# A change to a kernel

A Trainium2 kernel in Tile for eight cores. Each change is traced through the code before it is run; then its result is given, and at the end why.

## The reference

~~~python
import numpy as np
import jax
import jax.numpy as jnp
def _softmax(x, axis=-1):
    return jax.nn.softmax(x, axis=axis)
def _gelu(x):
    return jax.nn.gelu(x, approximate=True)
def _silu(x):
    return jax.nn.silu(x)
def _sigmoid(x):
    return jax.nn.sigmoid(x)
def _layernorm(x, axis=-1, eps=1e-05):
    m = jnp.mean(x, axis=axis, keepdims=True)
    v = jnp.var(x, axis=axis, keepdims=True)
    return (x - m) / jnp.sqrt(v + eps)
def _scatter_add(tgt, idx, src, axis=0):
    return tgt.at[idx].add(src)
def _segment_sum(src, seg, n):
    return jax.ops.segment_sum(src, seg, n)
kernel_name = 'mk_macaron_d1_jaxref_r8_9f22a4'
def setup_float32(seed: int=0):
    np.random.seed(seed)
    _w = jnp.asarray
    def _L0_attn_setup():
        import jax, jax.numpy as jnp
        import numpy as np
        N_HEAD = 32
        ROPE_BASE = 10000.0
        def _rope_cos_sin(T, n_elem, dtype):
            theta = 1.0 / ROPE_BASE ** (jnp.arange(0, n_elem, 2, dtype=dtype) / n_elem)
            seq_idx = jnp.arange(T, dtype=dtype)
            idx_theta = jnp.outer(seq_idx, theta)
            idx_theta2 = jnp.concatenate([idx_theta, idx_theta], axis=-1)
            return (jnp.cos(idx_theta2), jnp.sin(idx_theta2))
        def _apply_rope(x, cos, sin):
            d2 = x.shape[-1] // 2
            rot = jnp.concatenate([-x[..., d2:], x[..., :d2]], axis=-1)
            return x * cos + rot * sin
        key = jax.random.key(0)
        k1, k2, k3, k4 = jax.random.split(key, 4)
        B, T, C = (1, 256, 512)
        s_in = 1.0 / np.sqrt(C)
        return {'x': jax.random.normal(k1, (B, T, C), jnp.float32), 'w_attn': jax.random.normal(k2, (3 * C, C), jnp.float32) * s_in, 'w_proj': jax.random.normal(k3, (C, C), jnp.float32) * s_in, 'adapter_wte': jax.random.normal(k4, (10, C), jnp.float32), 'gating': jnp.ones((1,), jnp.float32)}
    _L0_attn_in = _L0_attn_setup()
    def _L0_ffn_setup():
        import jax, jax.numpy as jnp
        import numpy as np
        HIDDEN = 512
        INTER = 1376
        def _ternary_quantize(w):
            scale = jnp.mean(jnp.abs(w))
            return jnp.clip(jnp.round(w / scale), -1.0, 1.0) * scale
        key = jax.random.key(0)
        kx, kg, ku, kd = jax.random.split(key, 4)
        x = jax.random.normal(kx, (2, 256, HIDDEN), dtype=jnp.float32)
        w_gate = _ternary_quantize(jax.random.normal(kg, (INTER, HIDDEN), dtype=jnp.float32) * 0.02)
        w_up = _ternary_quantize(jax.random.normal(ku, (INTER, HIDDEN), dtype=jnp.float32) * 0.02)
        w_down = _ternary_quantize(jax.random.normal(kd, (HIDDEN, INTER), dtype=jnp.float32) * 0.02)
        return {'x': x, 'w_gate': w_gate, 'w_up': w_up, 'w_down': w_down}
    _L0_ffn_in = _L0_ffn_setup()
    _d = {'L0_attn_x': _L0_attn_in['x'], 'L0_attn_w_attn': _L0_attn_in['w_attn'], 'L0_attn_w_proj': _L0_attn_in['w_proj'], 'L0_attn_adapter_wte': _L0_attn_in['adapter_wte'], 'L0_attn_gating': _L0_attn_in['gating'], 'L0_ffn_w_gate': _L0_ffn_in['w_gate'], 'L0_ffn_w_up': _L0_ffn_in['w_up'], 'L0_ffn_w_down': _L0_ffn_in['w_down']}
    _x0 = _d['L0_attn_x']
    _d['L0_attn_x'] = jax.random.normal(jax.random.fold_in(jax.random.key(0), 1), (4, 512, 512), dtype=_x0.dtype)
    del _x0
    return _d
def reference_float32(L0_attn_x, L0_attn_w_attn, L0_attn_w_proj, L0_attn_adapter_wte, L0_attn_gating, L0_ffn_w_gate, L0_ffn_w_up, L0_ffn_w_down):
    def _L0_attn_ref(x, w_attn, w_proj, adapter_wte, gating):
        import jax, jax.numpy as jnp
        import numpy as np
        N_HEAD = 32
        ROPE_BASE = 10000.0
        def _rope_cos_sin(T, n_elem, dtype):
            theta = 1.0 / ROPE_BASE ** (jnp.arange(0, n_elem, 2, dtype=dtype) / n_elem)
            seq_idx = jnp.arange(T, dtype=dtype)
            idx_theta = jnp.outer(seq_idx, theta)
            idx_theta2 = jnp.concatenate([idx_theta, idx_theta], axis=-1)
            return (jnp.cos(idx_theta2), jnp.sin(idx_theta2))
        def _apply_rope(x, cos, sin):
            d2 = x.shape[-1] // 2
            rot = jnp.concatenate([-x[..., d2:], x[..., :d2]], axis=-1)
            return x * cos + rot * sin
        B, T, C = x.shape
        H = N_HEAD
        hd = C // H
        qkv = jnp.einsum('btc,oc->bto', x, w_attn)
        q, k, v = jnp.split(qkv, 3, axis=-1)
        q = q.reshape(B, T, H, hd).transpose(0, 2, 1, 3)
        k = k.reshape(B, T, H, hd).transpose(0, 2, 1, 3)
        v = v.reshape(B, T, H, hd).transpose(0, 2, 1, 3)
        cos, sin = _rope_cos_sin(T, hd, x.dtype)
        q = _apply_rope(q, cos, sin)
        k = _apply_rope(k, cos, sin)
        scores = jnp.einsum('bhqd,bhkd->bhqk', q, k) / jnp.sqrt(jnp.asarray(hd, x.dtype))
        causal = jnp.tril(jnp.ones((T, T), bool))
        scores = jnp.where(causal, scores, jnp.asarray(-jnp.inf, x.dtype))
        attn = jax.nn.softmax(scores, axis=-1)
        y = jnp.einsum('bhqk,bhkd->bhqd', attn, v)
        aT = adapter_wte.shape[0]
        prefix = adapter_wte[None]
        aqkv = jnp.einsum('btc,oc->bto', prefix, w_attn)
        _, ak, av = jnp.split(aqkv, 3, axis=-1)
        ak = ak.reshape(1, aT, H, hd).transpose(0, 2, 1, 3)
        av = av.reshape(1, aT, H, hd).transpose(0, 2, 1, 3)
        ascores = jnp.einsum('bhqd,xhkd->bhqk', q, ak) / jnp.sqrt(jnp.asarray(C, x.dtype))
        ascores = gating[0] * jax.nn.softmax(ascores.astype(jnp.float32), axis=-1).astype(q.dtype)
        y = y + jnp.einsum('bhqk,xhkd->bhqd', ascores, av)
        y = y.transpose(0, 2, 1, 3).reshape(B, T, C)
        return jnp.einsum('btc,oc->bto', y, w_proj)
    def _L0_ffn_ref(x, w_gate, w_up, w_down):
        import jax, jax.numpy as jnp
        import numpy as np
        HIDDEN = 512
        INTER = 1376
        def _ternary_quantize(w):
            scale = jnp.mean(jnp.abs(w))
            return jnp.clip(jnp.round(w / scale), -1.0, 1.0) * scale
        xf = x.astype(jnp.float32) / 128.0
        gate = jnp.einsum('bsh,ih->bsi', xf, w_gate)
        up = jnp.einsum('bsh,ih->bsi', xf, w_up)
        inter = jax.nn.silu(gate) * up
        inter_q = jnp.trunc(jnp.clip(inter * 128.0, -128.0, 127.0)).astype(jnp.int8)
        down = jnp.einsum('bsi,hi->bsh', inter_q.astype(jnp.float32), w_down)
        out = jnp.trunc(jnp.clip(down * 128.0, -128.0, 127.0)).astype(jnp.int8)
        return out
    x = L0_attn_x
    x = x + 0.5 * _L0_ffn_ref(_layernorm(x, axis=-1), L0_ffn_w_gate, L0_ffn_w_up, L0_ffn_w_down)
    x = x + _L0_attn_ref(_layernorm(x, axis=-1), L0_attn_w_attn, L0_attn_w_proj, L0_attn_adapter_wte, L0_attn_gating)
    x = x + 0.5 * _L0_ffn_ref(_layernorm(x, axis=-1), L0_ffn_w_gate, L0_ffn_w_up, L0_ffn_w_down)
    return x
_drawn_inputs = setup_float32
def setup_float32(seed=0):
    import zlib
    import numpy as np
    out = dict(_drawn_inputs(seed))
    spreads = {}
    factors = {}
    for name, (base, spread) in spreads.items():
        noise = np.random.default_rng([zlib.crc32(name.encode()), seed]).standard_normal(out[name].shape)
        drawn = base * np.exp(spread * noise) if base else spread * noise
        out[name] = jnp.asarray(drawn.astype(out[name].dtype))
    for name, factor in factors.items():
        out[name] = (out[name] * factor).astype(out[name].dtype)
    return out
def setup_inputs():
    return {k: jnp.asarray(v).astype(jnp.bfloat16) for k, v in setup_float32(0).items()}
def reference(**inputs):
    out = reference_float32(**{k: v.astype(jnp.float32) for k, v in inputs.items()})
    return jax.tree.map(lambda v: v.astype(jnp.bfloat16), out)
~~~

## The kernel

This version passes the check below.

~~~python
import numpy as np
import ml_dtypes
import concourse.bass as bass
import concourse.tile as tile
from concourse import mybir
from concourse.libnrt import (
    PhysicalAddress,
    get_dma_mask_from_physical,
    logical_to_physical_core_id,
)
BF = mybir.dt.bfloat16
F32 = mybir.dt.float32
I8 = mybir.dt.int8
ALU = mybir.AluOpType
AF = mybir.ActivationFunctionType
AX = mybir.AxisListType
LIMIT = 16.0 * 64.0**2
HF = 0.5 - 2.0**-17
I_TILES = [i * 128 for i in range(8)] + [992, 1120, 1248]
def input_shard_spec():
    return {"L0_attn_x": (("core_a", "core_b"), None, None)}
def _consts():
    ident = np.eye(128)
    r = np.arange(128)
    rot = r[:, None] == (r[None, :] ^ 8)
    mav = (r[:, None] // 16) == (r[None, :] // 16)
    tri = r[None, :] >= r[:, None]
    sel = np.zeros((128, 128))
    for a in range(10):
        sel[a, a::16] = 1
    par = np.stack([(r // 16) % 2 == 0, (r // 16) % 2 == 1], 1)
    ones = np.zeros((128, 2, 32))
    ones[:, 0, 0:16] = 1
    ones[:, 1, 16:32] = 1
    theta = 1.0 / 10000.0 ** (np.arange(0, 16, 2, dtype=np.float32) / np.float32(16))
    ang = np.outer(np.arange(512, dtype=np.float32), theta.astype(np.float32)).astype(np.float32)
    ang = np.concatenate([ang, ang], -1)
    cos, sin = np.cos(ang).T, np.sin(ang).T
    sgn = np.where(np.arange(16) < 8, -1.0, 1.0)[:, None]
    low = np.where(r[None, :] <= r[:, None], 3e38, -3e38)
    blk = r[:, None] // 16 == np.arange(32)[None, :]
    parts = [
        ident, rot, np.tile(cos, (8, 1)), np.tile(sin * sgn, (8, 1)), mav, tri, sel, par, ones.reshape(128, 64), low, blk
    ]
    names = ["ident", "rot", "cos", "sin", "mav", "tri", "sel", "par", "ones", "low", "blk"]
    offs, o = {}, 0
    for n, p in zip(names, parts):
        offs[n] = (o, o + p.shape[1])
        o += p.shape[1]
    return np.concatenate([p.astype(np.float32) for p in parts], 1).astype(ml_dtypes.bfloat16), offs
def kernel(tc, ins, outs):
    nc = tc.nc
    x, w_attn, w_proj = ins["L0_attn_x"], ins["L0_attn_w_attn"], ins["L0_attn_w_proj"]
    adapter, gating = ins["L0_attn_adapter_wte"], ins["L0_attn_gating"]
    w_gate, w_up, w_down = ins["L0_ffn_w_gate"], ins["L0_ffn_w_up"], ins["L0_ffn_w_down"]
    out = outs[0]
    cdata, coff = _consts()
    cdram = nc.inline_tensor(cdata, name="cdata")
    from contextlib import ExitStack
    with ExitStack() as es:
        P = es.enter_context(tc.sbuf_pool(name="persist", bufs=1))
        W = es.enter_context(tc.sbuf_pool(name="work", bufs=2))
        PR = es.enter_context(tc.sbuf_pool(name="probs", bufs=8))
        ordered = {
            mybir.EngineType.PE,
            mybir.EngineType.Activation,
            mybir.EngineType.DVE,
            mybir.EngineType.Pool,
            mybir.EngineType.SP,
        }
        pT = es.enter_context(tc.psum_pool(name="pT", bufs=2))
        pS = es.enter_context(tc.psum_pool(name="pS", bufs=2))
        pC = es.enter_context(tc.psum_pool(name="pC", bufs=2))
        def T(shape, dt=BF, name=None):
            return P.tile(shape, dt, name=name)
        xn_in = [T([128, 2, 4, 128], name=f"xn_in{p}") for p in range(2)]
        y_in = [T([128, 2, 2, 128], name=f"y_in{p}") for p in range(2)]
        every = [T([128, 8, 512], name=f"every{p}") for p in range(2)]
        part1 = ExitStack()
        part1.enter_context(tc.manual_schedule(engines=ordered))
        consts = T([128, cdata.shape[1]], name="consts")
        cid = coff["rot"][0]
        def C(n, rows=128):
            a, b = coff[n]
            return consts[0:rows, a:b]
        ident = C("ident")
        wrm = T([128, 512], name="wrm")
        nc.vector.memset(wrm[:], 0.0)
        neghalf = T([128, 1], F32, name="neghalf")
        nc.vector.memset(neghalf[:], -0.5)
        euler = T([128, 1], F32, name="euler")
        nc.vector.memset(euler[:], 2.718281828459045)
        onesf = T([128, 128], name="onesf")
        nc.vector.memset(onesf[:], 1.0)
        nhf = T([128, 1], F32, name="nhf")
        nc.vector.memset(nhf[:], -HF)
        dummy = T([1, 1], F32, name="dummy")
        ha = nc.scalar.partition_id() % 2
        xt = T([128, 2, 512], name="xt")
        for p in range(2):
            nc.scalar.dma_start(out=xt[:, p, :], in_=x[0, bass.ds(ha * 128 + p * 256, 128), :])
        nc.scalar.dma_start(out=consts[:, 0:cid], in_=cdram[:, 0:cid])
        nc.scalar.activation(out=dummy[:], in_=neghalf[0:1, :], func=AF.Silu)
        wgT = T([128, 4, 1376], name="wgT")
        wuT = T([128, 4, 1376], name="wuT")
        wdT = T([128, 11, 512], name="wdT")
        def load_gu(i0, i1):
            for w, t in ((w_gate, wgT), (w_up, wuT)):
                nc.sync.dma_start_transpose(out=t[:, :, i0:i1], in_=w[i0:i1, :])
        def load_d(a, n):
            i0 = I_TILES[a]
            nc.sync.dma_start_transpose(out=wdT[:, a : a + n, :], in_=w_down[:, i0 : i0 + n * 128])
        load_gu(0, 256)
        load_gu(256, 512)
        load_gu(512, 1024)
        load_d(0, 4)
        load_gu(1024, 1376)
        load_d(4, 4)
        load_d(8, 3)
        hs = nc.sync.partition_id() % 2
        waT = T([128, 3, 4, 256], name="waT")
        wvT = waT[:, 2]
        for w in (1, 0, 2):
            nc.sync.dma_start_transpose(out=waT[:, w], in_=w_attn[bass.ds(hs * 256 + w * 512, 256), :])
        nc.sync.dma_start(out=consts[:, cid:], in_=cdram[:, cid:])
        ad = T([10, 512], name="ad")
        nc.sync.dma_start(out=ad[:], in_=adapter[:, :])
        gt = T([128, 1], name="gt")
        nc.sync.dma_start(out=gt[:], in_=gating.rearrange("(a b) -> a b", a=1).broadcast_to([128, 1]))
        wp = T([128, 4, 512], name="wp")
        nc.sync.dma_start(out=wp[:], in_=w_proj.rearrange("(b p) c -> p b c", p=128))
        def layernorm_T(src, dst, src2=None, evac=nc.vector.tensor_copy):
            st = W.tile([128, 6], F32, name="st")
            mv = W.tile([128, 2], F32, name="mv")
            rs = W.tile([128, 1], F32, name="rs")
            xn = W.tile([128, 512], BF, name="xn")
            nc.vector.bn_stats(out=st[:], in_=src)
            nc.vector.bn_aggr(out=mv[:], in_=st[:])
            nc.vector.tensor_scalar(rs[:], mv[:, 1:2], 1e-5, None, op0=ALU.add)
            nc.gpsimd.tensor_tensor(out=rs[:], in0=rs[:], in1=neghalf[:], op=ALU.pow)
            yield
            nc.vector.tensor_scalar(xn[:], src if src2 is None else src2, mv[:, 0:1], rs[:], op0=ALU.subtract, op1=ALU.mult)
            ps = pT.tile([128, 4, 128], BF, name="ptx", tag="pT")
            for k in range(4):
                nc.tensor.transpose(ps[:, k, :], xn[:, k * 128 : k * 128 + 128], ident)
            yield
            evac(out=dst, in_=ps[:])
        def run(*gens):
            gens = list(gens)
            while gens:
                for g in list(gens):
                    if next(g, StopIteration) is StopIteration:
                        gens.remove(g)
        def ffn_mm(its, xnT, nt, pool, cols=None):
            ps = pool.tile([128, len(its), 2, nt], F32, name="gu", tag="pS" if pool is pS else "pT")
            for c in cols or (slice(0, nt),):
                for a, it in enumerate(its):
                    i0 = I_TILES[it]
                    for w, wt in enumerate((wgT, wuT)):
                        for k in range(4):
                            nc.tensor.matmul(
                                ps[:, a, w, c],
                                lhsT=wt[:, k, i0 : i0 + 128],
                                rhs=xnT(k, c),
                                start=k == 0,
                                stop=k == 3,
                            )
            return ps
        def ffn_act(ps, its, nt):
            q = len(its)
            shp = [128, q, nt]
            nm = f"{q * nt}"
            s = W.tile(shp, F32, name="silu", tag="silu" + nm)
            v = W.tile(shp, F32, name="vv", tag="vv" + nm)
            c = W.tile(shp, F32, name="clip", tag="clip" + nm)
            w8 = W.tile(shp, I8, name="w8", tag="w8" + nm)
            g, u = ps[:, :, 0, :], ps[:, :, 1, :]
            nc.scalar.activation(out=s[:], in_=g, func=AF.Silu, scale=1.0 / 128)
            nc.vector.tensor_tensor(out=v[:], in0=s[:], in1=u, op=ALU.mult)
            nc.vector.tensor_scalar(c[:], v[:], -HF, 0.0, op0=ALU.add, op1=ALU.max)
            nc.vector.scalar_tensor_tensor(out=w8[:], in0=v[:], scalar=HF, in1=c[:], op0=ALU.add, op1=ALU.min)
            return w8
        def ffn_body(groups, mm, nt, iq, down):
            w8s = []
            for i in range(len(groups) + 2):
                if i < len(groups):
                    w8s.append(ffn_act(mm(i), groups[i], nt))
                if 1 <= i <= len(groups):
                    its = groups[i - 1]
                    nc.scalar.mul(out=iq[:, its[0] : its[0] + len(its), :], in_=w8s[i - 1][:], mul=128.0)
                if i >= 2:
                    down(groups[i - 2])
                yield
        def ffn_out(ps, resid, dst, half=None, n=512):
            c = W.tile([128, n], F32, name="clip2", tag=f"clip2{n}")
            w8 = W.tile([128, n], I8, name="w82", tag=f"w82{n}")
            nc.scalar.activation(out=c[:], in_=ps, func=AF.Relu, bias=nhf[:], scale=1.0)
            nc.vector.scalar_tensor_tensor(out=w8[:], in0=ps, scalar=HF, in1=c[:], op0=ALU.add, op1=ALU.min)
            yield
            nc.vector.scalar_tensor_tensor(out=dst, in0=w8[:], scalar=0.5, in1=resid, op0=ALU.mult, op1=ALU.add)
            if half is not None:
                yield
                nc.scalar.mul(out=half, in_=w8[:], mul=0.5)
        IT_PAIRS = [[0, 1], [2, 3], [4, 5], [6, 7], [8, 9], [10]]
        warm = pS.tile([128, 512], F32, name="warm", tag="pS")
        for i in range(12):
            nc.tensor.matmul(warm[:], lhsT=wrm[:, 0:128], rhs=wrm[:], start=True, stop=True)
        xnT1 = T([128, 4, 2, 128], name="xnT1")
        run(*[layernorm_T(xt[:, p, :], xnT1[:, :, p, :]) for p in range(2)])
        nc.gpsimd.memset(every[0][:].bitcast(F32), 0.0)
        nc.gpsimd.memset(every[1][:].bitcast(F32), 0.0)
        vz = T([128, 4, 8, 96], name="vz")
        nc.gpsimd.memset(vz[:].bitcast(F32), 0.0)
        pa = [T([128, 32, 16], name=f"pa{p}") for p in range(2)]
        for p in range(2):
            nc.gpsimd.memset(pa[p][:].bitcast(F32), 0.0)
        nc.gpsimd.memset(wdT[0:32, 8, :], 0.0)
        iq1 = [T([128, 11, 128], name=f"iq1{t}") for t in range(2)]
        x1 = T([128, 2, 512], F32, name="x1")
        acc = [pC.tile([128, 512], F32, name=f"down{t}", tag="pC") for t in range(2)]
        w8s, pools = {}, [0]
        def M(t, i):
            pools[0] += 1
            pool = pS if pools[0] % 2 else pT
            w8s[t, i] = ffn_mm(IT_PAIRS[i], lambda k, c: xnT1[:, k, t, c], 128, pool)
        def A(t, i):
            w8s[t, i] = ffn_act(w8s[t, i], IT_PAIRS[i], 128)
        def U(t, i):
            M(t, i)
            A(t, i)
        def V(t, i):
            its = IT_PAIRS[i]
            nc.scalar.mul(out=iq1[t][:, its[0] : its[0] + len(its), :], in_=w8s.pop((t, i))[:], mul=128.0)
        def D(t, *pairs):
            for i in pairs:
                for it in IT_PAIRS[i]:
                    nc.tensor.matmul(
                        acc[t][:], lhsT=iq1[t][:, it, :], rhs=wdT[:, it, :], start=it == 0, stop=it == 10
                    )
        U(0, 0), U(0, 1), V(0, 0), U(1, 0), V(0, 1), U(1, 1), V(1, 0), U(0, 2), V(1, 1), U(0, 3), V(0, 2)
        D(0, 0, 1), U(1, 2), V(0, 3), U(0, 4), V(1, 2), U(0, 5), V(0, 4), U(1, 3), V(0, 5)
        D(0, 2, 3), U(1, 4), V(1, 3), D(0, 4, 5)
        def me(arm):
            lg = arm.logical
            base = lg - lg % 8
            phys = lambda r: logical_to_physical_core_id(base + r, arm.node_id_4, trn_type="TRN2")
            return lg % 8, phys
        def masks(ps, pds):
            taken, res = 0, []
            per = 16 // len(pds)
            for pd in pds:
                free = get_dma_mask_from_physical(ps, pd) & ~taken
                mine = [e for e in range(16) if free >> e & 1][:per]
                assert len(mine) == per, (ps, pd, free)
                m = sum(1 << e for e in mine)
                taken |= m
                res.append(m)
            return res
        def transfer(src, dst, pd, mask, sem):
            pa = PhysicalAddress.from_phys(pd)
            return bass.RemoteDMATransfer(
                dma_engine_mask=mask,
                srcs=[src],
                dsts=[bass.Dst(dst, rid=pa.rid, pnc=pa.pnc, write_sem=sem)],
            )
        def pair_send(parts, sem, acquire):
            for arm in tc.SwitchCoreId([mybir.EngineType.Pool], n=128):
                rank, phys = me(arm)
                h = rank % 2
                ps = phys(rank)
                members = [rank - h, rank - h + 1]
                ms = masks(ps, [phys(m) for m in members])
                trs = []
                for dh, (m, mask) in enumerate(zip(members, ms)):
                    src, dst = parts(h, dh)
                    trs.append(transfer(src, dst, phys(m), mask, sem.sem))
                cc.remote_dma_fused(trs)
            cc.wait_inc(sem, 16, acquire=[acquire])
        xnT2 = [T([128, 4, 128], name=f"xnT2{p}") for p in range(2)]
        wpT = T([128, 4, 512], name="wpT")
        def wp_T():
            for k2 in range(2):
                ps = pT.tile([128, 2, 4, 128], BF, name="ptw", tag="pT")
                for k in range(2):
                    for b in range(4):
                        kk = 2 * k2 + k
                        nc.tensor.transpose(ps[:, k, b, :], wp[:, b, kk * 128 : kk * 128 + 128], ident)
                nc.scalar.copy(out=wpT[:, 2 * k2 : 2 * k2 + 2, :], in_=ps[:].rearrange("p k b o -> p k (b o)"))
                yield
        def send_xn(p):
            pair_send(lambda h, dh: (xnT2[p][:], xn_in[p][:, h]), cc.sems[p], xn_in[p][:])
        half1 = T([128, 2, 512], name="half1")
        out0, out1 = (ffn_out(acc[p][:], xt[:, p, :], x1[:, p, :], half1[:, p, :] if p else None) for p in range(2))
        ln0 = layernorm_T(x1[:, 0, :], xnT2[0][:])
        ln1 = layernorm_T(x1[:, 1, :], xnT2[1][:], None, nc.scalar.copy)
        adT = T([128, 4, 10], name="adT")
        akb = T([128, 2, 8, 16], name="akb")
        av = T([10, 256], name="av")
        avb = T([128, 2, 128], name="avb")
        def adapter_kv():
            ps = pT.tile([128, 4, 16], BF, name="ptad", tag="pT")
            for kc in range(4):
                nc.tensor.transpose(ps[:, kc, 0:10], ad[:, kc * 128 : kc * 128 + 128], ident[0:10, 0:10])
            nc.vector.tensor_copy(out=adT[:], in_=ps[:, :, 0:10])
            yield
            psk = pT.tile([128, 2, 10], F32, name="psk", tag="pT")
            for c in range(2):
                for kc in range(4):
                    nc.tensor.matmul(
                        psk[:, c, :],
                        lhsT=waT[:, 1, kc, c * 128 : c * 128 + 128],
                        rhs=adT[:, kc, :],
                        start=kc == 0,
                        stop=kc == 3,
                    )
            nc.vector.memset(akb[:], 0.0)
            for c in range(2):
                nc.vector.tensor_tensor(
                    out=akb[:, c, :, 0:10],
                    in0=psk[:, c, :].unsqueeze(1).broadcast_to([128, 8, 10]),
                    in1=C("mav").rearrange("p (h a) -> p h a", h=8)[:, :, 0:10],
                    op=ALU.mult,
                )
            yield
            psv = pT.tile([128, 256], F32, name="psv", tag="pT")
            for kc in range(4):
                nc.tensor.matmul(psv[0:10], lhsT=adT[:, kc, :], rhs=wvT[:, kc], start=kc == 0, stop=kc == 3)
            nc.vector.tensor_scalar(av[:], psv[0:10], gt[0:10], None, op0=ALU.mult)
            yield
            psv2 = pT.tile([128, 2, 128], F32, name="psv2", tag="pT")
            nc.tensor.matmul(psv2[:], lhsT=C("sel", 10), rhs=av[:], start=True, stop=True)
            nc.vector.tensor_tensor(
                out=avb[:], in0=psv2[:], in1=C("mav").unsqueeze(1).broadcast_to([128, 2, 128]), op=ALU.mult
            )
            yield
        q8 = T([128, 2, 512], name="q8")
        kz = T([128, 2, 2, 512], name="kz")
        parf = T([128, 2], F32, name="parf")
        sqs = T([128, 2, 2, 512], name="sqs")
        ones = C("ones").rearrange("p (a b) -> p a b", a=2)
        tri = C("tri")
        yT = [T([128, 2, 2, 128], name=f"yT{p}") for p in range(2)]
        paT = [T([128, 2, 256], name=f"paT{p}") for p in range(2)]
        def vproj(p):
            xi = xn_in[p]
            for b in range(2):
                ps = pT.tile([128, 8, 2, 16], F32, name="psv_", tag="pT")
                for kc in range(4):
                    nc.tensor.matmul(ps[:], lhsT=xi[:, b, kc, :], rhs=wvT[:, kc], start=kc == 0, stop=kc == 3)
                dst = vz[:, 2 * p + b].rearrange("p a (e y) -> p a e y", e=2)
                nc.scalar.copy(out=dst[:, :, :, 0:16], in_=ps[:])
                yield
        def qk(p, w):
            xi = xn_in[p]
            tok = slice(p * 256, p * 256 + 256)
            ps = pT.tile([128, 2, 256], F32, name="psqk", tag="pT")
            for c in range(2):
                for kc in range(4):
                    nc.tensor.matmul(
                        ps[:, c, :],
                        lhsT=waT[:, w, kc, c * 128 : c * 128 + 128],
                        rhs=xi[:, :, kc, :],
                        start=kc == 0,
                        stop=kc == 3,
                    )
            raw = W.tile([128, 2, 256], BF, name="raw")
            nc.scalar.copy(out=raw[:], in_=ps[:])
            if p:
                nc.gpsimd.tensor_tensor(out=sqs[:, 1 - w, :, tok], in0=raw[:], in1=raw[:], op=ALU.mult)
            else:
                nc.scalar.activation(out=sqs[:, 1 - w, :, tok], in_=raw[:], func=AF.Square)
            yield
            ps2 = pT.tile([128, 2, 256], F32, name="psrot", tag="pT")
            nc.tensor.matmul(ps2[:], lhsT=C("rot"), rhs=raw[:], start=True, stop=True)
            t1 = W.tile([128, 2, 256], BF, name="t1")
            t2 = W.tile([128, 2, 256], BF, name="t2")
            cos, sin = (C(n)[:, tok].unsqueeze(1).broadcast_to([128, 2, 256]) for n in ("cos", "sin"))
            (nc.vector if w or p else nc.gpsimd).tensor_tensor(out=t1[:], in0=raw[:], in1=cos, op=ALU.mult)
            yield
            nc.vector.tensor_tensor(out=t2[:], in0=ps2[:], in1=sin, op=ALU.mult)
            if w == 0:
                nc.vector.tensor_tensor(out=q8[:, :, tok], in0=t1[:], in1=t2[:], op=ALU.add)
            else:
                nc.vector.tensor_tensor(out=t1[:], in0=t1[:], in1=t2[:], op=ALU.add)
                nc.vector.tensor_scalar(kz[:, :, 0, tok], t1[:], C("par")[:, 0:1], None, op0=ALU.mult)
                if p:
                    nc.vector.tensor_scalar(kz[:, :, 1, tok], t1[:], C("par")[:, 1:2], None, op0=ALU.mult)
                else:
                    nc.scalar.activation(out=kz[:, :, 1, tok], in_=t1[:], func=AF.Copy, scale=parf[:, 1:2])
            yield
        def adapter_attn(p):
            ps = pT.tile([128, 2, 16, 16], F32, name="psas", tag="pT")
            for b in range(2):
                for c in range(2):
                    nc.tensor.matmul(
                        ps[:, b, 8 * c : 8 * c + 8, :],
                        lhsT=q8[:, c, (2 * p + b) * 128 : (2 * p + b + 1) * 128],
                        rhs=akb[:, c],
                        start=True,
                        stop=True,
                    )
            s = ps[:].rearrange("p b h a -> p (b h) a")[:, :, 0:10]
            mx = W.tile([128, 32], F32, name="amx")
            e = W.tile([128, 32, 10], F32, name="aexp")
            nc.vector.tensor_reduce(out=mx[:], in_=s, axis=AX.X, op=ALU.max)
            nc.vector.tensor_tensor(
                out=e[:], in0=s, in1=mx[:].unsqueeze(2).broadcast_to([128, 32, 10]), op=ALU.subtract
            )
            yield
            nc.scalar.activation(out=e[:], in_=e[:], func=AF.Exp, scale=512.0**-0.5)
            sm = W.tile([128, 32], F32, name="asum")
            yield
            nc.vector.tensor_reduce(out=sm[:], in_=e[:], axis=AX.X, op=ALU.add)
            nc.vector.reciprocal(out=sm[:], in_=sm[:])
            nc.vector.tensor_tensor(
                out=pa[p][:, :, 0:10], in0=e[:], in1=sm[:].unsqueeze(2).broadcast_to([128, 32, 10]), op=ALU.mult
            )
            yield
            pst = pT.tile([128, 2, 2, 128], BF, name="ptpa", tag="pT")
            for b in range(2):
                for c in range(2):
                    nc.tensor.transpose(
                        pst[:, c, b, :],
                        pa[p][:, b * 16 + c * 8 : b * 16 + c * 8 + 8, :].rearrange("p h a -> p (h a)"),
                        ident,
                    )
            nc.vector.tensor_copy(out=paT[p][:], in_=pst[:].rearrange("p c b q -> p c (b q)"))
            yield
        ssm = T([64, 2, 2], F32, name="ssm")
        flag = T([1, 1], mybir.dt.int32, name="flag")
        esc = T([128, 2], F32, name="esc")
        guard = {}
        ssq = {}
        def bounds_mm(p):
            ps = pT.tile([64, 2, 256], F32, name="ssq", tag="pT")
            for w in range(2):
                for c in range(2):
                    nc.tensor.matmul(
                        ps[32 * c : 32 * c + 32, w, :],
                        lhsT=C("blk"),
                        rhs=sqs[:, w, c, p * 256 : p * 256 + 256],
                        start=True,
                        stop=True,
                        tile_position=(0, 32 * c),
                    )
            ssq[p] = ps
        def bounds_max(p):
            nc.vector.tensor_reduce(out=ssm[:, p, :], in_=ssq[p][:], axis=AX.X, op=ALU.max)
        def decide(p):
            b2 = W.tile([64, 2], F32, name="b2")
            ok = W.tile([64, 1], BF, name="ok")
            if p:
                nc.vector.tensor_tensor(out=b2[:], in0=ssm[:, 0, :], in1=ssm[:, 1, :], op=ALU.max)
            bb = b2 if p else ssm[:, 0, :]
            nc.vector.tensor_scalar(ok[:], bb[:, 0:1], bb[:, 1:2], LIMIT, op0=ALU.mult, op1=ALU.is_le)
            ps = pT.tile([128, 1], F32, name="cnt", tag="pT")
            nc.tensor.matmul(ps[:], lhsT=onesf[0:64, :], rhs=ok[:], start=True, stop=True)
            nc.vector.tensor_scalar(esc[:, p : p + 1], ps[:], 63.5, 0.25, op0=ALU.is_gt, op1=ALU.mult)
            if p:
                nc.vector.tensor_scalar(flag[:], ps[0:1], 63.5, None, op0=ALU.is_lt)
        def load_flag():
            guard["rv"] = nc.values_load(
                flag[:],
                engines=(mybir.EngineType.Pool, mybir.EngineType.PE, mybir.EngineType.DVE),
                min_val=0,
                max_val=1,
                skip_runtime_bounds_check_because="a comparison",
            )
        def exact(p):
            with tc.If(guard["rv"] > 0):
                accs = pC.tile([128, 4, 128], F32, name="accx", tag="pC")
                for b in range(2):
                    for c in range(2):
                        nk = (2 * p + b + 1) * 128
                        q0 = (2 * p + b) * 128
                        acc = accs[:, 2 * b + c, :]
                        for hd in range(8):
                            m, hi = hd // 2, hd % 2
                            rows = slice(32 * m, 32 * m + 32)
                            ps = pS.tile([128, 512], F32, name="sx", tag="pS")
                            nc.tensor.matmul(
                                ps[:, 0:nk],
                                lhsT=q8[rows, c, q0 : q0 + 128],
                                rhs=kz[rows, c, hi, 0:nk],
                                start=True,
                                stop=True,
                                tile_position=(32 * m, 0),
                            )
                            nc.vector.tensor_tensor(
                                out=ps[:, nk - 128 : nk], in0=ps[:, nk - 128 : nk], in1=C("low"), op=ALU.min
                            )
                            mx = W.tile([128, 1], F32, name="mxx")
                            z = W.tile([128, 1], F32, name="zx")
                            ex = W.tile([128, 512], F32, name="ex", tag="clip2512")
                            pr = W.tile([128, 512], BF, name="prx", tag="xn")
                            nc.vector.tensor_reduce(out=mx[:], in_=ps[:, 0:nk], axis=AX.X, op=ALU.max)
                            nc.vector.tensor_scalar(
                                ex[:, 0:nk], ps[:, 0:nk], mx[:], 0.25, op0=ALU.subtract, op1=ALU.mult
                            )
                            nc.gpsimd.tensor_tensor(
                                out=ex[:, 0:nk], in0=euler[:].broadcast_to([128, nk]), in1=ex[:, 0:nk], op=ALU.pow
                            )
                            nc.vector.tensor_reduce(out=z[:], in_=ex[:, 0:nk], axis=AX.X, op=ALU.add)
                            nc.vector.reciprocal(out=z[:], in_=z[:])
                            nc.vector.tensor_scalar(pr[:, 0:nk], ex[:, 0:nk], z[:], None, op0=ALU.mult)
                            pt = pT.tile([128, 4, 128], BF, name="ptxx", tag="pT")
                            for kb in range(nk // 128):
                                nc.tensor.transpose(pt[:, kb, :], pr[:, kb * 128 : kb * 128 + 128], ident)
                            prT = W.tile([128, 4, 128], BF, name="prT", tag="raw")
                            nc.vector.tensor_copy(out=prT[:, 0 : nk // 128], in_=pt[:, 0 : nk // 128])
                            for kb in range(nk // 128):
                                nc.tensor.matmul(
                                    acc[32 * m : 32 * m + 32, :],
                                    lhsT=vz[:, kb, 4 * c + m, 32 * hi : 32 * hi + 32],
                                    rhs=prT[:, kb, :],
                                    start=hi == 0 and kb == 0,
                                    stop=hi == 1 and kb == nk // 128 - 1,
                                    tile_position=(0, 32 * m),
                                    skip_group_check=True,
                                )
                        ax = W.tile([128, 128], F32, name="ax")
                        nc.vector.tensor_copy(out=ax[:], in_=acc)
                        ya = pT.tile([128, 128], F32, name="yax", tag="pT")
                        nc.tensor.matmul(
                            ya[:], lhsT=avb[:, c, :], rhs=paT[p][:, c, b * 128 : b * 128 + 128], start=True, stop=True
                        )
                        nc.vector.tensor_tensor(out=yT[p][:, b, c, :], in0=ax[:], in1=ya[:], op=ALU.add)
        def scores(p, c, u, un):
            e = u // 2
            tot = un[-1][3] + un[-1][2]
            ps = pS.tile([128, 2, 512], F32, name="sc", tag="pS")
            if p:
                nc.tensor.matmul(ps[:, 0, 0:256], lhsT=wrm[:, 0:128], rhs=wrm[:, 0:256], start=True, stop=True)
            for kb, qs, n, off in un:
                for hi in range(2):
                    m = 2 * (u % 2) + hi
                    rows = slice(32 * m, 32 * m + 32)
                    nc.tensor.matmul(
                        ps[:, hi, off : off + n],
                        lhsT=kz[rows, c, e, kb * 128 : kb * 128 + 128],
                        rhs=q8[rows, c, 256 * p + qs : 256 * p + qs + n],
                        start=True,
                        stop=True,
                        tile_position=(32 * m, 0),
                    )
            pr = PR.tile([128, 2, 512], BF, name="pr")
            nc.scalar.activation(out=pr[:, :, 0:tot], in_=ps[:, :, 0:tot], func=AF.Exp, scale=esc[:, p : p + 1])
            return pr
        def mask(p, un, pr):
            if un[0][0] == 2 * p:
                d = pr[:].rearrange("p h (b x) -> p h b x", x=256)[:, :, :, 0:128]
                nc.vector.tensor_tensor(
                    out=d, in0=d, in1=tri.unsqueeze(1).unsqueeze(1).broadcast_to([128, 2, 2, 128]), op=ALU.mult
                )
        def pv(p, c, un, e, prs, nz):
            nkb = 2 * p + 2
            for kb, qs, n, off in un:
                for z in range(2):
                    first = kb == 0 and e == 0 and z == 0
                    for m in range(4):
                        nc.tensor.matmul(
                            nz[32 * m : 32 * m + 32, z, qs : qs + n],
                            lhsT=ones[:, e, :] if z else vz[:, kb, 4 * c + m, 32 * e : 32 * e + 32],
                            rhs=prs[m // 2][:, m % 2, off : off + n],
                            start=first,
                            stop=kb == nkb - 1 and e == 1,
                            tile_position=(0, 32 * m),
                            skip_group_check=True,
                        )
        rzs = {}
        def norm(p, c):
            nz = nzs[p, c]
            rz = W.tile([128, 256], F32, name="rz")
            nc.scalar.activation(out=rz[:], in_=nz[:, 1, :], func=AF.Ln)
            last = nc.scalar.activation(out=rz[:], in_=rz[:], func=AF.Exp, scale=-1.0)
            nc.vector.tensor_tensor(out=rz[:], in0=nz[:, 0, :], in1=rz[:], op=ALU.mult)
            rzs[p, c] = rz
            return last
        def addy(p, c):
            ya = pT.tile([128, 256], F32, name="ya", tag="pT")
            nc.tensor.matmul(ya[:], lhsT=avb[:, c, :], rhs=paT[p][:, c, :], start=True, stop=True)
            nc.vector.tensor_tensor(
                out=yT[p][:, :, c, :],
                in0=rzs[p, c][:].rearrange("p (b q) -> p b q", b=2),
                in1=ya[:].rearrange("p (b q) -> p b q", b=2),
                op=ALU.add,
            )
        SHAPES = [
            [[(0, 0, 256, 0), (1, 128, 128, 256)]],
            [[(0, 0, 256, 0), (1, 0, 256, 256)], [(2, 0, 256, 0), (3, 128, 128, 256)]],
        ]
        batches = [(p, c, un, e) for p in range(2) for c in range(2) for un in SHAPES[p] for e in range(2)]
        nzs = {}
        def attention(plan):
            def flush(late):
                (p, c, un, e), prs = late
                if (p, c) not in nzs:
                    nzs[p, c] = pC.tile([128, 2, 256], F32, name="nz", tag="pC")
                pv(p, c, un, e, prs, nzs[p, c])
            late, open_ = None, None
            for b, (p, c, un, e) in enumerate(batches):
                prs = []
                for m in range(2):
                    prs.append(scores(p, c, 2 * e + m, un))
                    for f in plan.pop(2 * b + m, ()):
                        f()
                    if open_:
                        mask(*open_)
                    open_ = p, un, prs[-1]
                if late:
                    flush(late)
                late = (p, c, un, e), prs
            mask(*open_)
            flush(late)
            assert not plan, plan
        def send_y(p):
            pair_send(lambda h, dh: (yT[p][:, dh], y_in[p][:, h]), cc.sems[2 + p], y_in[p][:])
        x2 = T([128, 2, 512], F32, name="x2")
        fin = T([128, 2, 512], name="fin")
        xnT3 = [T([128, 4, 128], name=f"xnT3{p}") for p in range(2)]
        def proj(p, pj, start):
            for kc in range(4):
                nc.tensor.matmul(
                    pj[:],
                    lhsT=y_in[p][:, kc // 2, kc % 2, :],
                    rhs=wpT[:, kc, :],
                    start=start and kc == 0,
                    stop=kc == 3,
                )
        def proj_ln0():
            pj = pT.tile([128, 512], F32, name="pj", tag="pT")
            proj(0, pj, True)
            nc.vector.tensor_tensor(out=x2[:, 0, :], in0=pj[:], in1=x1[:, 0, :], op=ALU.add)
            yield from layernorm_T(x2[:, 0, :], xnT3[0][:])
        def proj_ln1():
            pj = pC.tile([128, 512], F32, name="pj", tag="pC")
            nc.tensor.matmul(pj[:], lhsT=ident, rhs=xt[:, 1, :], start=True, stop=False)
            nc.tensor.matmul(pj[:], lhsT=ident, rhs=half1[:, 1, :], start=False, stop=False)
            yield
            proj(1, pj, False)
            nc.scalar.copy(out=x2[:, 1, :], in_=pj[:])
            yield from layernorm_T(pj[:], xnT3[1][:], x2[:, 1, :])
        def ffn2(p):
            iq2 = W.tile([128, 11, 128], BF, name="iq2")
            ac = pC.tile([128, 512], F32, name="dn2", tag="pC")
            def down(its):
                for it in its:
                    nc.tensor.matmul(ac[:], lhsT=iq2[:, it, :], rhs=wdT[:, it, :], start=it == 0, stop=it == 10)
            yield from ffn_body(
                IT_PAIRS,
                lambda i: ffn_mm(IT_PAIRS[i], lambda k, c: xnT3[p][:, k, c], 128, pT if i % 2 else pS),
                128,
                iq2,
                down,
            )
            yield from ffn_out(ac[:], x2[:, p, :], fin[:, p, :])
        def gather(p):
            for arm in tc.SwitchCoreId([mybir.EngineType.Pool], n=128):
                rank, phys = me(arm)
                if rank != 0:
                    ps, pd = phys(rank), phys(0)
                    cc.remote_dma_fused(
                        [transfer(fin[:, p, :], every[p][:, rank], pd, get_dma_mask_from_physical(ps, pd), cc.sems[4 + p].sem)]
                    )
                else:
                    n_eng = sum(bin(get_dma_mask_from_physical(phys(r), phys(0))).count("1") for r in range(1, 8))
                    cc.wait_inc(cc.sems[4 + p], n_eng, acquire=[every[p][:]])
            nc.sync.dma_start(out=out[0, 256 * p : 256 * p + 128, :], in_=fin[:, p, :])
            for r in range(1, 8):
                t0 = 256 * p + (r % 2) * 128
                nc.sync.dma_start(out=out[r // 2, t0 : t0 + 128, :], in_=every[p][:, r, :])
        def chain(*gs):
            for g in gs:
                yield from g
        akv, a0, a1 = adapter_kv(), adapter_attn(0), adapter_attn(1)
        q0, q1, k0, k1, v0, v1 = qk(0, 0), qk(1, 0), qk(0, 1), qk(1, 1), vproj(0), vproj(1)
        l0, l1 = proj_ln0(), proj_ln1()
        def st(*gs):
            return [lambda g=g: next(g, None) for g in gs]
        def dense(n):
            ps = pS.tile([128, 512], F32, name="warm", tag="pS")
            for _ in range(n):
                nc.tensor.matmul(ps[:], lhsT=wrm[:, 0:128], rhs=wrm[:], start=True, stop=True)
        wpt = wp_T()
        next(out0)
        M(1, 5)
        D(1, 0, 1)
        V(1, 4)
        run(out0)
        next(ln0)
        cc = es.enter_context(
            tc.collective(
                replica_groups=[list(range(8))],
                shared_outs=[t[:] for t in (*xn_in, *y_in, *every)],
                sems=6,
            )
        )
        A(1, 5)
        D(1, 2, 3)
        V(1, 5)
        nc.scalar.preload_act_table_set("natural_log_exp_and_others")
        dense(3)
        next(ln0)
        run(ln0)
        send_xn(0)
        D(1, 4, 5)
        next(out1)
        next(out1)
        next(ln1)
        run(wpt)
        dense(2)
        nc.vector.tensor_copy(out=parf[:], in_=C("par"))
        next(k0)
        next(q0)
        next(k0)
        next(ln1)
        run(ln1)
        send_xn(1)
        dense(1)
        next(k0)
        next(q0)
        dense(1)
        bounds_mm(0)
        next(q0)
        bounds_max(0)
        for f in st(v0, v0, k1):
            f()
        decide(0)
        run(out1)
        N = lambda p, c: (lambda: norm(p, c))
        Y = lambda p, c: (lambda: addy(p, c))
        plan = {
            0: st(q1),
            1: st(k1, akv),
            2: st(k1, q1, akv),
            3: st(q1),
            4: st(v1) + [lambda: bounds_mm(1)],
            5: st(v1) + [lambda: bounds_max(1)],
            6: st(akv) + [lambda: decide(1)],
            7: [N(0, 0), load_flag] + st(akv),
            8: st(a0),
            9: st(a0),
            10: st(a0),
            11: [N(0, 1)],
            12: st(a0),
            13: [Y(0, 0), Y(0, 1)],
            14: st(a1),
            15: [lambda: exact(0), lambda: send_y(0)] + st(a1),
            16: st(a1),
            18: st(a1),
            19: [N(1, 0)],
            20: [Y(1, 0)] + st(l0),
            21: st(l0),
            22: st(l0),
        }
        attention(plan)
        part1.close()
        last_exp = norm(1, 1)
        addy(1, 1)
        for g in (akv, a0, a1, q0, q1, k0, k1, v0, v1, l0, wpt):
            assert next(g, None) is None
        es.enter_context(tc.issue_after(last_exp.ins))
        nc.scalar.preload_act_table(AF.Silu)
        f0, f1 = ffn2(0), ffn2(1)
        next(f0)
        exact(1)
        send_y(1)
        next(l1)
        next(f0)
        next(f0)
        next(l1)
        next(f0)
        next(l1)
        next(f0)
        next(f0)
        run(l1)
        run(f0)
        gather(0)
        run(f1)
        gather(1)
~~~

## The check

Each version is built for the chip and then run in the instruction-level simulator with its race detector on. The run must end, and the outputs must be finite and agree with the reference within bounds. A version can fail by a data race, a semaphore race, a deadlock, NaN or inf, wrong values, a read of memory that it has not written, or a refusal by the build. The simulator fills memory that was never written with NaN and refuses most reads of bytes that still belong to an earlier tile. Tile gives a tile its slot at its first write; tiles of one tag take their slots in the order in which the code first writes them, while other ready work may be reordered; a deadlock over slots is found when the kernel is built.

## Change 1, to the kernel above

~~~diff
--- before.py
+++ after.py
@@ -24,7 +24,7 @@
     r = np.arange(128)
     rot = r[:, None] == (r[None, :] ^ 8)
     mav = (r[:, None] // 16) == (r[None, :] // 16)
-    tri = r[None, :] >= r[:, None]
+    tri = np.concatenate([np.where(r[None, :] >= r[:, None], 0.0, -30000.0), np.zeros((128, 128))], 1)
     sel = np.zeros((128, 128))
     for a in range(10):
         sel[a, a::16] = 1
@@ -529,8 +529,9 @@
             e = u // 2
             tot = un[-1][3] + un[-1][2]
             ps = pS.tile([128, 2, 512], F32, name="sc", tag="pS")
-            if p:
-                nc.tensor.matmul(ps[:, 0, 0:256], lhsT=wrm[:, 0:128], rhs=wrm[:, 0:256], start=True, stop=True)
+            diagonal = un[0][0] == 2 * p
+            if not diagonal:
+                nc.tensor.matmul(ps[:, 0, 0:384], lhsT=wrm[:, 0:128], rhs=wrm[:, 0:384], start=True, stop=True)
             for kb, qs, n, off in un:
                 for hi in range(2):
                     m = 2 * (u % 2) + hi
@@ -539,19 +540,25 @@
                         ps[:, hi, off : off + n],
                         lhsT=kz[rows, c, e, kb * 128 : kb * 128 + 128],
                         rhs=q8[rows, c, 256 * p + qs : 256 * p + qs + n],
-                        start=True,
+                        start=kb == un[0][0] or not diagonal,
                         stop=True,
                         tile_position=(32 * m, 0),
+                        skip_group_check=diagonal,
                     )
+            if diagonal:
+                for hi in range(2):
+                    for kb, qs, n, off in un:
+                        nc.tensor.matmul(
+                            ps[:, hi, off : off + 128],
+                            lhsT=ident,
+                            rhs=tri[:, 0:128],
+                            start=False,
+                            stop=True,
+                            skip_group_check=True,
+                        )
             pr = PR.tile([128, 2, 512], BF, name="pr")
             nc.scalar.activation(out=pr[:, :, 0:tot], in_=ps[:, :, 0:tot], func=AF.Exp, scale=esc[:, p : p + 1])
             return pr
-        def mask(p, un, pr):
-            if un[0][0] == 2 * p:
-                d = pr[:].rearrange("p h (b x) -> p h b x", x=256)[:, :, :, 0:128]
-                nc.vector.tensor_tensor(
-                    out=d, in0=d, in1=tri.unsqueeze(1).unsqueeze(1).broadcast_to([128, 2, 2, 128]), op=ALU.mult
-                )
         def pv(p, c, un, e, prs, nz):
             nkb = 2 * p + 2
             for kb, qs, n, off in un:
@@ -597,20 +604,16 @@
                 if (p, c) not in nzs:
                     nzs[p, c] = pC.tile([128, 2, 256], F32, name="nz", tag="pC")
                 pv(p, c, un, e, prs, nzs[p, c])
-            late, open_ = None, None
+            late = None
             for b, (p, c, un, e) in enumerate(batches):
                 prs = []
                 for m in range(2):
                     prs.append(scores(p, c, 2 * e + m, un))
                     for f in plan.pop(2 * b + m, ()):
                         f()
-                    if open_:
-                        mask(*open_)
-                    open_ = p, un, prs[-1]
                 if late:
                     flush(late)
                 late = (p, c, un, e), prs
-            mask(*open_)
             flush(late)
             assert not plan, plan
         def send_y(p):
@@ -723,23 +726,22 @@
         bounds_mm(0)
         next(q0)
         bounds_max(0)
-        for f in st(v0, v0, k1):
+        decide(0)
+        for f in st(v0, v0):
             f()
-        decide(0)
-        run(out1)
         N = lambda p, c: (lambda: norm(p, c))
         Y = lambda p, c: (lambda: addy(p, c))
         plan = {
-            0: st(q1),
-            1: st(k1, akv),
-            2: st(k1, q1, akv),
-            3: st(q1),
-            4: st(v1) + [lambda: bounds_mm(1)],
+            0: st(k1),
+            1: st(q1, akv),
+            2: st(k1, akv),
+            3: st(k1, q1),
+            4: st(q1, v1) + [lambda: bounds_mm(1)],
             5: st(v1) + [lambda: bounds_max(1)],
             6: st(akv) + [lambda: decide(1)],
             7: [N(0, 0), load_flag] + st(akv),
             8: st(a0),
-            9: st(a0),
+            9: st(a0) + [lambda: run(out1)],
             10: st(a0),
             11: [N(0, 1)],
             12: st(a0),
~~~

### Trace

1. Hunks in order.
   - `tri` becomes [128, 256]: 0.0 where column >= row, else -30000, then 128 zero columns. `consts` grows by 128 bf16 columns.
   - `scores`: the filler matmul runs only off the diagonal and covers 384 columns of `ps[:, 0]`.
   - Score matmuls use `start=kb == un[0][0] or not diagonal`, and four identity matmuls add `tri[:, 0:128]` in tag pS.
   - `mask` and its calls in `attention` are removed (DVE work on `pr`).
   - `decide(0)` moves before `v0`, `k1`'s first step moves into the plan, and `run(out1)` moves to plan slot 9.
   - Plan slots 0 to 4 and 9 change.

2. Constants. Offsets come from `p.shape[1]`. `cid` is the start of `rot`, still 128, so both loads cover the wider array: 1890 columns become 2018, or 4036 bytes. `persist` is about 126 KB, `work` about 35 KB and `probs` 16 KB, far below 208 KiB, so 256 more bytes fit. The later constants `par`, `ones`, `low` and `blk` are reached by name and shift by an even 256 bytes. `tri` is read only by the new matmul, which takes the first 128 columns.

3. Is the mask's orientation right? Scores are [key partition, query column], and `lhsT=ident, rhs=tri[:, 0:128]` gives out[k, q] = tri[k, q], zero for q >= k. For p=0, (0,0,256,0) has its diagonal at columns 0:128 and (1,128,128,256) at 256:384. For p=1, (2,0,256,0) and (3,128,128,256) give the same columns. The old `(b x)` view with x=256, slice 0:128, named the same ones.

4. Do the written-bits give a sum? `ps` is [128, 2, 512] F32, so each `hi` is one 2 KiB bank. At p=0, c=0, u=0:
   - kb=0, hi=0: start=True, M=128, which clears bank 0 over all four quadrants and writes 0:256.
   - kb=0, hi=1: the same in bank 1.
   - kb=1, both hi: start=False on 256:384, where the bits are clear, so it overwrites.
   - Identity: start=False on 0:128 and 256:384, where the bits are set, so it adds.
   
   By the Trainium skill's PSUM page, the start clears a whole bank over the written quadrants, and a matmul without it overwrites clear columns and adds on set ones. Columns 128:256 keep plain scores. Columns 384:512 are unwritten, but `tot` is 384 and `pv` reads at most `off + n` = 384. NaN left in a fresh bank is overwritten, never added to.

5. Is a partial sum lost by a second start? On the diagonal there is one start per bank. Off it (p=1, kb 0 and 1) each score has start=True, but nothing accumulates and data outlives a bit clear. The filler over 0:384 is overwritten by scores at 0:256 and 256:512, so all 512 columns read are scores. `wrm` has 512 written columns.

6. Do row tiles collide in a bank? For u=0, hi=0 uses row tile 0 into bank 0 and hi=1 uses tile 32 into bank 1, so no two different 32-row tiles share a bank. The identity matmul uses all 128 rows, after the score of row tile 32m in the same bank. The tensor-engine page has matmuls start and end in program order, while the PSUM page warns of different row tiles of one tiling mode in one bank. A full-array matmul needs the row strip the score is using, so it is not a disjoint tile running beside it. The mixed case in this direction is not measured in the Trainium skill and remains a small risk.

7. Checks on these matmuls: the scores on the diagonal and the identity matmuls all carry `skip_group_check`, the first score included. Operands are bf16 in SBUF with N at most 256 and fp32 output within one bank, which is legal.

8. Values. -30000 is -29952 in bf16. Unmasked elements gain an exact 0. Masked ones reach exp(0.25 * about -29952), which is 0. With `esc` = 0 the product is 0 and exp gives 1: finite and unmasked, but then `flag` is 1 and `exact` rewrites `yT`. Each query keeps its own key, so the `Ln` argument is positive.

9. Removed waits: `mask` ordered ACT to DVE to PE on `pr`. Now PE reads what ACT wrote, and `pv` of a batch comes one batch later. The tile's own dependency orders it.

10. `decide(0)` needs `ssm[:, 0, :]`, written by `bounds_max(0)` one line above, and `onesf`. It writes `esc[:, 0:1]` before slot 0 reads it.

11. Do pT's two slots deadlock? Before attention, `psrot` of q0 and `ssq` are both held; q0's third step and `bounds_max(0)` free them, then `cnt` and two `psv_` follow.
    - Slot 0: k1 psqk, read at once.
    - Slot 1: q1 psqk, then ptad.
    - Slot 2: k1 psrot held, psk in the other.
    - Slot 3: k1's third step frees psrot, then q1 psrot is held.
    - Slot 4: q1's third step frees it, psv_ comes and goes, ssq held.
    - Slot 5: psv_ in the other, then `bounds_max(1)` frees ssq.
    - Slot 6 onward is unchanged.
    
    At no point is a third needed.

12. Work tags. `raw`: k1 takes one, q1 the other; k1's last read is in slot 2, q1's in slot 3. `t1`: k1 in slot 2, finished in slot 3, then q1. With two buffers each, no write waits on later code.

13. Is p=1 data ready? k1 has steps in slots 0, 2, 3 and q1 in 1, 3, 4. Both `sqs` halves exist by slot 1, before `bounds_mm(1)` in 4. `kz` and `q8` for p=1 are first read at slot 8. v0 ran before attention. v1 still runs in 4 and 5. Three k1, three q1 and four akv steps satisfy the closing asserts.

14. `run(out1)` in slot 9 is only the third segment: `half1` from `w8`. `x1[:, 1]` was written by the second `next`. Tag w82512 has two buffers, used by out0 and out1; the third user is in `ffn2`. `proj_ln1` reads `half1` only after attention. `clip2512`, shared with `exact`, was last read in out1's first step. No cross-core wait moved on Pool.

15. Weighing: no fault followed to failure. The riskiest new access is the identity matmul accumulating onto row-tiled scores in the same bank. It is closed by `start=kb == un[0][0] or not diagonal`, giving one clear per bank, with in-order matmuls behind it. The forecast is that the version passes, with a residue on how the mixed tile sizes are checked.

Verdict before the run: it passes the check (chance of passing: 86 in 100).

### Result

The version passed the check.

## Why change 1 passed

A near version gave wrong values:

~~~text
AssertionError: relative error 1.416315e-01 > 2e-2
assert 0.1416314880312745 < 0.02
~~~

From that version to this one:

~~~diff
--- before.py
+++ after.py
@@ -25,5 +25,5 @@
     rot = r[:, None] == (r[None, :] ^ 8)
     mav = (r[:, None] // 16) == (r[None, :] // 16)
-    tri = np.where(r[None, :] >= r[:, None], 0.0, -30000.0)
+    tri = np.concatenate([np.where(r[None, :] >= r[:, None], 0.0, -30000.0), np.zeros((128, 128))], 1)
     sel = np.zeros((128, 128))
     for a in range(10):
@@ -541,7 +541,8 @@
                         lhsT=kz[rows, c, e, kb * 128 : kb * 128 + 128],
                         rhs=q8[rows, c, 256 * p + qs : 256 * p + qs + n],
-                        start=True,
+                        start=kb == un[0][0] or not diagonal,
                         stop=True,
                         tile_position=(32 * m, 0),
+                        skip_group_check=diagonal,
                     )
             if diagonal:
@@ -551,5 +552,5 @@
                             ps[:, hi, off : off + 128],
                             lhsT=ident,
-                            rhs=tri,
+                            rhs=tri[:, 0:128],
                             start=False,
                             stop=True,
~~~

The easiest place to break is the bank shared by both diagonal score blocks. At p=0, kb=0 writes columns 0:256 and kb=1 writes 256:384 of `ps[:, hi]`, one 2 KiB bank. The masks are then added with `start=False` on 0:128 and 256:384.

The rule is from the Trainium skill's PSUM page. A matmul with start clears the written-bits of the whole bank over the quadrants it writes, not the data. A later matmul without start adds where the bit is set and overwrites where it is clear.

`start=kb == un[0][0] or not diagonal` gives each bank one start. The second score block finds clear bits and overwrites, the first block's bits survive, and both masks add.

The near version had `start=True` on both scores. The second start cleared the bits of 0:128, so the identity matmul replaced those scores with plain 0 and -29952. Causality held, but every allowed key in those 128 columns got weight exp(0)=1. The values are finite but wrong, which fits `relative error 1.416315e-01 > 2e-2`; the message names no tensor, so this link is by the differing lines. Of the other differences, the widened `tri` with `rhs=tri[:, 0:128]` feeds the same 128 columns, and `skip_group_check=diagonal` on the scores changes no operand and no start. Off the diagonal nothing accumulates, so two starts are harmless there.

The trace in hindsight. Step 4 decided it, by following the bits through both score blocks and the masks; step 5 closed the off-diagonal case.

Step 13 is false in "`kz` and `q8` for p=1 are first read at slot 8". Only `q8` is. Slots 8 to 11 use kb 0 and 1; `kz` columns from 256 on are first read at slot 12, batch 6. This only widens the margin.

Step 2 leaves `sel` out of the shifted constants; it too is reached by name.

The pass settles, for the checker, the checks of step 7, the residue step 15 names and the slot order of step 11. Step 6's doubt about a full-array matmul behind a row-tiled one in the same bank is settled only for the simulator; on the chip it is not run.

To carry over. When a mask or bias is added by matmul onto several blocks in one PSUM bank, list every start into that bank and quadrant in issue order. Any start there on other columns, between a block's write and its accumulating matmul, turns the add into an overwrite.
